# A change to a kernel

A Trainium2 kernel in raw Bass. Each change is traced through the code before it is run; then its result is given, and at the end why.

## The inputs

From the reference program:

~~~python
kernel_name = 'mk_audio_tower_d2_tok_aud1d768_r4_823f70'
~~~

The reference program's inputs, by name, type and shape:

~~~text
x: float32 [16, 40000]
L0_tok_mel_filters: float32 [40, 51]
L0_tok_dct: float32 [13, 40]
L0_tok_w_proj: float32 [13, 192]
L0_tok_b_proj: float32 [192]
L0_attn_w_qkv: float32 [192, 576]
L0_attn_w_proj: float32 [192, 192]
L0_attn_b_proj: float32 [192]
L0_ffn_Wr: float32 [192, 8]
L0_ffn_br: float32 [8]
L0_ffn_Wgu: float32 [8, 192, 384]
L0_ffn_bgu: float32 [8, 384]
L0_ffn_Wd: float32 [8, 192, 192]
L0_ffn_bd: float32 [8, 192]
L1_attn_w_qkv: float32 [576, 192]
L1_attn_b_qkv: float32 [576]
L1_attn_w_proj: float32 [192, 192]
L1_attn_b_proj: float32 [192]
L1_attn_projection: float32 [64, 16]
L1_ffn_router_w: float32 [16, 192]
L1_ffn_w1: float32 [192, 3072]
L1_ffn_w2: float32 [3072, 192]
~~~

## The kernel

This version passes the check below. Parts that the changes do not touch are left out, as marked.

~~~python
from contextlib import ExitStack
import numpy as np
import concourse.bass as bass
from concourse import mybir
F32 = mybir.dt.float32
ALU = mybir.AluOpType
ACT = mybir.ActivationFunctionType
AX = mybir.AxisListType
B = 16
P = 125
N = 2 * P
G = 2 * B
C = 192
HEADS = 12
DH = C // HEADS
VW = DH + 1
FRAME = 100
BINS = FRAME // 2 + 1
MELS = 40
MFCC = 13
TOPK = 100
E0 = 8
# ... lines 23 to 25 left out
M = 64
EPS_LN = 1e-5
EPS_LOG = 1e-6
EPS_RELU = 1e-3
ALPHA = 1.702
LIMIT = 7.0
BIG = 3.0e38
CH = 2 * N
NCH = B * N // CH
ROUNDS = (TOPK + 7) // 8
WINDOW = 16
AIM = TOPK - WINDOW // 2 - 0.5
GUESS = 0.2833 / 2.7
FULL = 1024.0
SHIFT = (WINDOW - 0.5) / 2
EDGE = (WINDOW / 2) ** 2 - ((WINDOW - 1) / 2) ** 2
SLOPE = 1.0 / (2.7 * 193.2)
FAR = 4096.0
UH = 4
UT = 2 * UH
UNITS = 3 * B
UB = 6
class Chain:
    def __init__(self, eng, sem):
        self.eng, self.sem, self.k = eng, sem, 0
    def start(self):
        self.eng.sem_clear(self.sem)
        self.k = 0
    def mark(self, ins):
        self.k += 1
        ins.then_inc(self.sem, 1)
    def settle(self):
        if self.k:
            self.wait()
    def wait(self, but=0):
        self.eng.wait_ge(self.sem, self.k - but)
    def link(self, ins):
        self.mark(ins)
        self.wait()
def ge(eng, sem, value):
    if isinstance(value, int) and value <= 0:
        return
    eng.wait_ge(sem, value)
def batches(eng, body):
    body(0, 0, True, False)
    body(1, 1, False, False)
    with eng.Fori(2, B - 2, 2) as i:
        body(i, 0, False, False)
        body(i + 1, 1, False, False)
    body(B - 2, 0, False, False)
    body(B - 1, 1, False, True)
def unit(b, g, p, k):
    n = g - k
    bb, gg, pp = b + n // 3, n % 3, (p + n // 3) % 2
    if isinstance(bb, int) and not 0 <= bb < B:
        return None
    return bb, gg, pp, 3 * bb + gg, 3 * pp + gg
def qk_slot(u):
    return u[4] % 2
n_par = qk_slot
X_AT = 40
LG_AT = 41
COMB_AT = 46
UP_AT = 47
DOWN_AT = UP_AT + 3
END_AT = UP_AT + 15
CN_AT = END_AT + 3
CX_AT = CN_AT + 1
CQ_AT = CX_AT + 1
CF_AT = CQ_AT + 2
CC_AT = CF_AT + 6
CO_AT = CC_AT + 1
CT_AT = CO_AT + 1
CP_AT = CT_AT + 1
CEND_AT = CP_AT + 1
SLOTS = 12 * (B - 1) + CEND_AT + 1
GUS, DNS = 3, 4
RING = 4
def slots():
    for T in range(SLOTS):
        yield T, T // 12, T // 4 % 3, T % 4, T // 12 % 2
def at_slot(T, offset):
    b, rest = divmod(T - offset, 12)
    return b if rest == 0 and 0 <= b < B else None
def m0_at(T, offset):
    b, t = divmod(T - offset, 12)
    return (b, t) if 0 <= b < B else None
def has(b):
    return not isinstance(b, int) or 0 <= b < B
def build(nc, d, out):
    with ExitStack() as ctx:
        def sb(name, shape):
            return ctx.enter_context(nc.sbuf_tensor(name, shape, F32))
        def sem(name):
            return ctx.enter_context(nc.semaphore(name))
        bank = [ctx.enter_context(nc.psum_tensor(f"bank{i}", [128, 512], F32)) for i in range(8)]
# ... lines 122 to 128 left out
        at = [0]
        def phase():
            at[0] = 0
        def own(shape, area=arena):
            n = int(np.prod(shape[1:]))
            at[0] += n
            assert at[0] <= area.shape[1], (at[0], area.shape)
            v = area[0:shape[0], at[0] - n:at[0]]
            names = "abcde"[:len(shape) - 1]
            if len(names) == 1:
                return v
            sizes = {k: x for k, x in zip(names, shape[1:])}
            return v.rearrange(f"p ({' '.join(names)}) -> p {' '.join(names)}", **sizes)
# ... lines 142 to 153 left out
        sums = [sb(f"sums{i}", [P, 2, 6]) for i in range(3)]
# ... lines 155 to 157 left out
        mv = [sb(f"mv{i}", [P, G, 2]) for i in range(4)]
        std = sb("std", [P, G, 1])
        rstd = [sb(f"rstd{i}", [P, G, 1]) for i in range(4)]
        xn = sb("xn", [P, 2, 2, 256])
        xT = sb("xT", [128, 2, 2, N])
# ... lines 163 to 174 left out
        T_LO, Y_LO, T_HI, Y_HI = range(4)
# ... lines 176 to 194 left out
        side = ctx.enter_context(nc.sbuf_tensor("side", [P, 2, 3 * UT], mybir.dt.int32))
        lost = ctx.enter_context(nc.sbuf_tensor("lost", [1, 1], mybir.dt.int32))
        badi = ctx.enter_context(nc.sbuf_tensor("badi", [1, 1], mybir.dt.int32))
# ... lines 198 to 219 left out
        rows = nc.dram_tensor("comb_rows", [2, E0, N], F32, kind="Internal").ap()
# ... lines 221 to 238 left out
        loaded = {n: sem("ld_" + n) for n in ("tok", "a", "b", "c", "d")}
# ... lines 240 to 279 left out
        ring_set = [sem(f"ring_set{i}") for i in range(RING)]
        up_ps = [sem("up_ps0"), sem("up_ps1")]
        gate_set, u_set, tanh_set = sem("gate_set"), sem("u_set"), sem("tanh_set")
        gc_set, act_set = sem("gc_set"), sem("act_set")
        gelu_set = sem("gelu_set")
        hid_set = [sem("hid_set0"), sem("hid_set1")]
        down_ps = [sem("down_ps0"), sem("down_ps1")]
        stored = [sem("stored_even"), sem("stored_odd")]
        cq_ps, cq_set = sem("cq_ps"), sem("cq_set")
        cv_ps, cv_set = sem("cv_ps"), sem("cv_set")
        f_ps, f_set = sem("f_ps"), sem("f_set")
        ctx_ps, ctx_set = sem("ctx_ps"), sem("ctx_set")
        co_ps = sem("co_ps")
        block = ctx.enter_context(nc.Block())
        LOADS = {
            "tok": ["dct", "wtok", "dft", "mel2"],
            "a": ["iota", "ident", "a_qk", "a_v", "a_p"],
            "b": ["b_r", "b_bg", "b_bu", "b_bd"],
            "c": ["c_qk", "c_v", "c_bd", "c_p"],
            "d": ["d_r", "d_1", "d_2"],
        }
        n_loads = {k: 16 * len(v) for k, v in LOADS.items()}
        n_loads["tok"] += 32
        n_loads["c"] += 48
        MO = {0: dict(ph=1, E=E0, load="b"), 1: dict(ph=3, E=E1, load="d")}
        def ring_value(b, s):
            return 64 * b + (16, 32, 64)[s // RING]
        @block.sync
        def _(sp):
            def load_up(n):
                ge(sp, up_ps[0], n + 1 - GUS)
                s = n % 12
                for i, name in enumerate(("b_g", "b_u")):
                    sp.dma_start(wgu[:, n % GUS, i, :, :],
                                 d[name][:, :, 128 * s:128 * s + 128]).then_inc(wgu_set[n % GUS], 16)
            def load_down(n):
                ge(sp, down_ps[0], n + 1 - DNS)
                sp.dma_start(wdn[:, n % DNS, :], d["b_d"][:, n % 12, :]).then_inc(wdn_set[n % DNS], 16)
            def spread_rows(b):
                dr = rows[b % 2]
                sp.wait_ge(ct_set[0], b + 1)
                ge(sp, gc_set, 12 * (b - 1))
                sp.dma_start(dr, combT[0:E0, b % 2, :]).then_inc(row_set[0], 16)
                sp.wait_ge(row_set[0], 16 * (b + 1))
                for s in range(T0):
                    n = 12 * b + s
                    ge(sp, gc_set, n + 1 - RING)
                    dst = ring[:, s % RING, :]
                    if s < E0:
                        sp.dma_start(dst, dr[s:s + 1, :].to_broadcast([128, N])).then_inc(ring_set[s % RING], 16)
                    else:
                        for lo in (0, 1):
                            e = 2 * (s - E0) + lo
                            sp.dma_start(dst[64 * lo:64 * lo + 64, :],
                                         dr[e:e + 1, :].to_broadcast([64, N])).then_inc(ring_set[s % RING], 16)
                    if n + 2 < 12 * B:
                        load_up(n + 2)
                    if n + 1 < 12 * B:
                        load_down(n + 1)
            sp.dma_start(frames, d["frames"]).then_inc(loaded["tok"], 16)
            for k in ("tok", "a", "b", "c", "d"):
                if k == "d":
                    load_up(0)
                    load_up(1)
                    load_down(0)
                    for b in range(B):
                        spread_rows(b)
                    sp.wait_ge(h_set["B"], B)
                if k == "tok":
                    sp.dma_start(mel_tok[MELS:MELS + 1, :], d["btok"]).then_inc(loaded["tok"], 16)
                for name in LOADS[k]:
                    sp.dma_start(w[name][:], d[name]).then_inc(loaded[k], 16)
                if k == "c":
                    bias, of = w["c_bqk"], d["c_bqk"]
                    sp.dma_start(bias[:, 0:4], of).then_inc(loaded[k], 16)
                    sp.dma_start(bias[64:128, 4:8], of[0:64, :]).then_inc(loaded[k], 16)
                    sp.dma_start(bias[0:64, 4:8], of[64:128, :]).then_inc(loaded[k], 16)
        @block.gpsimd
        def _(pool):
            pool.memset(lge, 1.0)
            pool.memset(ones_col[:], 1.0)
            pool.memset(c_log[:], EPS_LOG)
            pool.memset(c_ln[:], EPS_LN)
            pool.memset(vaug[:], 1.0)
            pool.memset(vc[:], 1.0)
            pool.memset(cbd[:], 0.0)
            pool.memset(lg[:], -BIG)
            pool.memset(carrier[0:1, 1:4], 0.0)
            pool.memset(t8[:], -BIG).then_inc(consts_set, 1)
            def spread(b, p):
                pool.wait_ge(row_set[1], (b + 1) * 16)
                ge(pool, hid_set[1], (b - 1) * 12)
                pool.tensor_tensor(carrier[0:1, 1:2], carrier[0:1, 2:3], carrier[0:1, 2:3], ALU.add)
                ins = pool.partition_broadcast(cbcs[:, p, :, :].rearrange("q e n -> q (e n)"), crows)
                ins.then_inc(bc_set, 1)
            def body(b, p, first, last):
                if first:
                    spread(0, 0)
                if not last:
                    spread(b + 1, 1 - p)
            batches(pool, body)
        @block.tensor
        def _(pe):
            ident = w["ident"]
            def two_k(dst, lhs, rhs):
                for t in (0, 1):
                    ins = pe.matmul(dst, lhs(t), rhs(t), start=t == 0, stop=t == 1)
                return ins
            def transposes(src, dst):
                for t in (0, 1):
                    for half in (0, 1):
                        ins = pe.transpose(dst[:, t * N + half * P:t * N + half * P + P],
                                           src[:, half, 128 * t:128 * t + 128], ident[0:P, 0:P])
                return ins
            def x_transpose(ph, b, p, src=None):
                pe.wait_ge(xn_set[ph], b + 1)
                transposes(xn[:, p, :, :] if src is None else src, bank[0]).then_inc(xt_ps[ph], 1)
            def token_major(dst, b, p, wt, n, src=xT):
                for half in (0, 1):
                    ins = two_k(dst[0:P, half * n:half * n + n],
                                lambda t: src[:, p, t, half * P:half * P + P],
                                lambda t: wt[:, t, :])
                return ins
            pe.wait_ge(loaded["tok"], n_loads["tok"])
            pe.wait_ge(consts_set, 1)
            pe.matmul(bank[5][0:MELS, 0:C], w["dct"][:], w["wtok"][:],
                      start=True, stop=True).then_inc(w_tok_ps, 1)
            for c in range(NCH + 2):
                if c < NCH:
                    ge(pe, sq_set, c - 1)
                    pe.matmul(bank[c % 2][0:2 * BINS, 0:CH], w["dft"][:],
                              frames[:, c * CH:(c + 1) * CH], start=True, stop=True).then_inc(dft_ps, 1)
                if 1 <= c <= NCH:
                    k = c - 1
                    pe.wait_ge(sq_set, k + 1)
                    ge(pe, log_set, k)
                    pe.matmul(bank[4][0:MELS, 0:CH], w["mel2"][:], sq[:, k % 2, :],
                              start=True, stop=True).then_inc(mel_ps, 1)
                if c >= 2:
                    k = c - 2
# ... lines 420 to 427 left out
                    ins.then_inc(tok_ps, 1)
            pe.wait_ge(loaded["a"], n_loads["a"])
            pe.wait_ge(under_set, 1)
            def a_qk(u):
                b, g, p, n, _ = u
                pe.wait_ge(xt_set[0], b + 1)
                ge(pe, qk_set, n)
                ge(pe, bad_read, n - 5)
                for i in (0, 1):
                    ins = two_k(bank[1][:, i * N:(i + 1) * N],
                                lambda t: w["a_qk"][:, t, g, i, :],
                                lambda t: xT[:, p, t, :])
                ins.then_inc(qk_ps, 1)
            def a_v(b, p):
                pe.wait_ge(xt_set[0], min(b + 2, B))
                token_major(bank[0], b, p, w["a_v"], C).then_inc(v_ps, 1)
            def a_scores(u, s):
                n = u[3]
                if s == 0:
                    pe.wait_ge(qk_set, n + 1)
                ge(pe, s_set, UH * n + s)
                r = 32 * s
                for half in (0, 1):
                    ins = pe.matmul(bank[2][0:P, half * (N + 1):(half + 1) * (N + 1)],
                                    qk[r:r + DH, qk_slot(u), 0, half * P:half * P + P],
                                    qk[r:r + DH, qk_slot(u), 1, :], start=True, stop=True)
                ins.then_inc(s_ps, 1)
            def a_flag(n):
                pe.wait_ge(bad_set, n + 1)
                ge(pe, bad_read, n)
                pe.wait_ge(qk_set, min(n + 6, UNITS))
                pe.matmul(bank[1][0:1, 2 * N:2 * N + 1], bad[:], ones_col[0:P, :],
                          start=True, stop=True).then_inc(bad_ps, 1)
            def a_pt(u, s):
                n = u[3]
                pe.wait_ge(p_set, UH * n + s + 1)
                ge(pe, pt_set, UH * n + s)
                for kh in (0, 1):
                    for half in (0, 1):
                        ins = pe.transpose(
                            bank[3][0:P, kh * N + half * P:kh * N + half * P + P],
                            p_sb[:, s % 2, half, kh * P:kh * P + P], ident[0:P, 0:P])
                ins.then_inc(pt_ps, 1)
            def a_pv(u, s):
# ... lines 472 to 482 left out
                ins.then_inc(pv_ps, 1)
            def o_transpose(k, b, dst):
                pe.wait_ge(o_set[k], b + 1)
                transposes(o_sb[:], dst).then_inc(ot_ps[k], 1)
            def project(k, b, dst, wp):
                pe.wait_ge(ot_set[k], b + 1)
                for half in (0, 1):
                    ins = two_k(dst[0:P, half * C:(half + 1) * C],
                                lambda t: oT[:, t, half * P:half * P + P],
                                lambda t: wp[:, t, :])
                ins.then_inc(proj_ps[k], 1)
            def a_proj(b):
                project(0, b, bank[0], w["a_p"])
            def route(m, b, p):
                E = MO[m]["E"]
                pe.wait_ge(xt_set[MO[m]["ph"]], b + 1)
                if m == 0:
                    token_major(bank[0], b, p, w["b_r"], E, xTb).then_inc(lg_ps[0], 1)
                else:
                    ge(pe, ct_set[1], b)
                    token_major(bank[4], b, p, w["d_r"], E).then_inc(lg_ps[1], 1)
            def comb_transpose(m, b, p):
                pe.wait_ge(comb_set[m], b + 1)
                E = MO[m]["E"]
                for half in (0, 1):
                    ins = pe.transpose(bank[4 * m][0:E, 64 + half * P:64 + half * P + P],
                                       comb[:, half, 0:E], ident[0:P, 0:P])
                ins.then_inc(ct_ps[m], 1)
            def m0_up(b, s):
                n = 12 * b + s
                pe.wait_ge(wgu_set[n % GUS], 32 * (n // GUS + 1))
                ge(pe, u_set, n)
                for i in (0, 1):
                    ins = two_k(bank[5][:, i * N:(i + 1) * N],
                                lambda t: wgu[:, n % GUS, i, t, :], lambda t: xTb[:, b % 2, t, :])
                ins.then_inc(up_ps[0], 1)
            def m0_down(b, s):
                D = bank[6]
# ... lines 521 to 536 left out
            def c_qk(b, i):
                if i == 0:
                    pe.wait_ge(xt_set[2], b + 1)
                    ge(pe, h_set["C"], b)
                else:
                    pe.wait_ge(cq_set, 4 * b + 2)
                for tile in (0, 1):
                    at = (0, 128, C, 256)[2 * i + tile]
                    ins = two_k(bank[7][:, tile * N:(tile + 1) * N],
                                lambda t: w["c_qk"][:, t, at:at + 128], lambda t: xTc[:, t, :])
                ins.then_inc(cq_ps, 1)
            def c_v(b):
                pe.wait_ge(xt_set[2], b + 1)
                pe.wait_ge(bad_read, min(3 * b + 13, UNITS))
                for half in (0, 1):
                    ins = two_k(bank[1][0:P, half * C:half * C + C],
                                lambda t: xTc[:, t, half * P:half * P + P], lambda t: w["c_v"][:, t, :])
                ins.then_inc(cv_ps, 1)
            def c_feature(b, u):
# ... lines 556 to 559 left out
                F = bank[7]
# ... lines 561 to 575 left out
            def c_ctx(b):
                pe.wait_ge(f_set, 6 * b + 6)
                pe.wait_ge(cv_set, b + 1)
                for t in range(HEADS // 2):
                    for half in (0, 1):
                        ins = pe.matmul(bank[7][:, t * 2 * VW:(t + 1) * 2 * VW],
                                        kp[:, half, 128 * t:128 * t + 128],
                                        vc[:, half, 2 * t:2 * t + 2, :],
                                        start=half == 0, stop=half == 1)
                ins.then_inc(ctx_ps, 1)
            def c_out(b):
                pe.wait_ge(ctx_set, b + 1)
                for half in (0, 1):
                    for t in range(HEADS // 2):
                        at = (half * HEADS + 2 * t) * VW
                        ins = pe.matmul(bank[7][0:P, at:at + 2 * VW],
                                        qp[:, t, half * P:half * P + P], cbd[:, t, :],
                                        start=True, stop=True)
                ins.then_inc(co_ps, 1)
            x_transpose(0, 0, 0)
            a_qk(unit(0, 0, 0, 0))
            pe.wait_ge(loaded["b"], n_loads["b"])
            pe.wait_ge(loaded["c"], n_loads["c"])
            pe.wait_ge(bd2_set, 1)
            for T, i, g, s, p in slots():
# ... lines 601 to 629 left out
                if step:
# ... lines 631 to 633 left out
                    elif t < 8:
                        c_feature(b, t - 2)
                    elif t == 8:
                        c_ctx(b)
                    elif t == 9:
                        c_out(b)
                    elif t == 10:
                        o_transpose(1, b, bank[7])
                    else:
                        project(1, b, bank[7], w["c_p"])
                if was[0]:
                    a_pv(*was)
                b = at_slot(T, LG_AT)
                if b is not None:
                    route(0, b, b % 2)
                b = at_slot(T, CX_AT)
                if b is not None:
                    pe.wait_ge(dl_set[0], min(b + 3, B))
                    x_transpose(2, b, b % 2, xnb)
                if g == 1 and s == 3 and has(i + 1):
                    ge(pe, v_set, i)
                    ge(pe, dl_set[0], i - 2)
                    ge(pe, xt_set[2], i - 4)
                    x_transpose(0, i + 1, 1 - p)
                if g == 2 and s == 0 and has(i):
                    ge(pe, dl_set[0], i - 2)
                    a_v(i, p)
                if g == 2 and s == 3 and has(i - 2):
                    ge(pe, ct_set[0], i - 2)
                    pe.wait_ge(v_set, min(i + 1, B))
                    o_transpose(0, i - 2, bank[0])
                step = m0_at(T, UP_AT)
                if step:
                    m0_up(*step)
            def m1_up(b, p, s):
                ge(pe, gelu_set, 12 * b + s - 2)
                for i in (0, 1):
                    at = 128 * (2 * s + i)
                    ins = two_k(bank[1 + s % 3][:, i * N:(i + 1) * N],
                                lambda t: w["d_1"][:, t, at:at + 128], lambda t: xT[:, p, t, :])
                ins.then_inc(up_ps[1], 1)
            def m1_down(b, p, s):
                D = bank[5 + p]
                if s == 0:
                    ge(pe, h_set["D"], b - 1)
                pe.wait_ge(hid_set[1], 12 * b + s + 1)
                for i in (0, 1):
                    for half in (0, 1):
                        ins = pe.matmul(D[0:P, half * C:(half + 1) * C],
                                        hid[:, s % 2, i, half * P:half * P + P], w["d_2"][:, 2 * s + i, :],
                                        start=(s == 0 and i == 0 and half == 0),
                                        stop=(s == 11 and i == 1), skip_group_check=True)
                ins.then_inc(down_ps[1], 1)
            def moe():
                pe.wait_ge(loaded["d"], n_loads["d"])
                def body(b, p, first, last):
                    if first:
                        x_transpose(3, 0, 0)
                        route(1, 0, 0)
                        comb_transpose(1, 0, 0)
                    for s in range(12):
                        m1_up(b, p, s)
                        if s >= 2:
                            m1_down(b, p, s - 2)
                        elif not first:
                            m1_down(b - 1, 1 - p, 10 + s)
                        if not last:
                            if s == 1:
                                x_transpose(3, b + 1, 1 - p)
                            if s == 2:
                                route(1, b + 1, 1 - p)
                            if s == 6:
                                comb_transpose(1, b + 1, 1 - p)
                batches(pe, body)
                m1_down(B - 1, 1, 10)
                m1_down(B - 1, 1, 11)
            moe()
        @block.scalar
        def _(sc):
            sc.wait_ge(consts_set, 1)
            for c in range(NCH + 1):
                if c < NCH:
                    sc.wait_ge(dft_ps, c + 1)
                    ge(sc, mel_ps, c - 1)
                    sc.activation(sq[:, c % 2, :], bank[c % 2][0:2 * BINS, 0:CH],
                                  ACT.Square).then_inc(sq_set, 1)
                if c >= 1:
                    k = c - 1
                    sc.wait_ge(mel_ps, k + 1)
                    ge(sc, tok_ps, k - 1)
                    sc.activation(lge[0:MELS, k % 2, :], bank[4][0:MELS, 0:CH], ACT.Ln,
                                  bias=c_log[0:MELS, :]).then_inc(log_set, 1)
            def norm_std(ph):
                sc.wait_ge(stat_set[ph], B)
                sc.activation(std[:], mv[ph][:, :, 1:2], ACT.Sqrt, bias=c_ln[0:P, :]).then_inc(std_set[ph], 1)
            def x_copy(ph, b, p, users, dst=xT):
                sc.wait_ge(xt_ps[ph], b + 1)
                for s, v in users:
                    ge(sc, s, v)
                sc.copy(dst[:, p, 0, :], bank[0][:, 0:N])
                sc.copy(dst[:, p, 1, :], bank[0][:, N:2 * N]).then_inc(xt_set[ph], 1)
            def o_copy(k, b, src):
                sc.wait_ge(ot_ps[k], b + 1)
                if k == 0:
                    ge(sc, proj_ps[1], b - 3)
                else:
                    sc.wait_ge(proj_ps[0], min(b + 4, B))
                sc.copy(oT[:, 0, :], src[:, 0:N])
                sc.copy(oT[:, 1, :], src[:, N:2 * N]).then_inc(ot_set[k], 1)
            norm_std(0)
            def a_qk(u):
                n = u[3]
                sc.wait_ge(qk_ps, n + 1)
                ge(sc, s_ps, UH * (n - 1))
                sc.copy(qk[:, qk_slot(u), 0, 0:N], bank[1][:, 0:N])
                sc.activation(qk[:, qk_slot(u), 1, 0:N], bank[1][:, N:2 * N], ACT.Copy,
                              accum_out=qk[:, qk_slot(u), 1, N:N + 1]).then_inc(qk_set, 1)
            def a_v(b, p):
                sc.wait_ge(v_ps, b + 1)
                ge(sc, pv_ps, 12 * (b - 1))
                for half in (0, 1):
                    ins = sc.copy(vaug[:, p, half, :, 0:DH],
                                  bank[0][0:P, half * C:(half + 1) * C].rearrange("p (a d) -> p a d", a=HEADS))
                ins.then_inc(v_set, 1)
            def a_s(u, s):
                n, ub = u[3:]
                if s == 0:
                    ge(sc, p_set, UH * (n - 5))
                sc.wait_ge(s_ps, UH * n + s + 1)
                sc.copy(s_sb[:, ub, 2 * s:2 * s + 2, :].rearrange("p t n -> p (t n)"),
                        bank[2][0:P, 0:2 * (N + 1)]).then_inc(s_set, 1)
# ... lines 765 to 785 left out
            def a_pt(u, s):
                n = u[3]
                sc.wait_ge(pt_ps, UH * n + s + 1)
                ge(sc, pv_ps, UH * n + s - 1)
                sc.copy(pT[:, s % 2, :, :].rearrange("p g n -> p (g n)"),
                        bank[3][0:P, 0:2 * N]).then_inc(pt_set, 1)
            def a_exp(u, s):
                n, ub = u[3:]
                ge(sc, p_set, UH * n + s - 1)
                for half in (0, 1):
                    t = 2 * s + half
                    ins = sc.activation(e_sb[:, s % 2, half, :], s_sb[:, ub, t, 0:N], ACT.Exp,
                                        bias=nmx[:, ub, t:t + 1], scale=float(DH) ** -0.5)
                ins.then_inc(e_set, 1)
            x_copy(0, 0, 0, [])
            a_qk(unit(0, 0, 0, 0))
            def ct_copy(m, b, p):
                E = MO[m]["E"]
                sc.wait_ge(ct_ps[m], b + 1)
                ge(sc, row_set[m], 16 * (b - 1))
                if m == 0:
                    ge(sc, down_ps[0], 12 * (b - 1))
                sc.copy(combT[0:E, p, :], bank[4 * m][0:E, 64:64 + N]).then_inc(ct_set[m], 1)
            def send_row(b, p):
                sc.wait_ge(ct_set[1], b + 1)
                ge(sc, bc_set, b)
                sc.dma_start(crows, combT[0:E1, p, :]).then_inc(row_set[1], 16)
            def store(b, p):
                sc.wait_ge(h_set["D"], b + 1)
                sc.dma_start(out[b], osb[:, p, :, :]).then_inc(stored[p], 16)
            def r_exp(m, b):
                E = MO[m]["E"]
                sc.wait_ge(dl_set[m], b + 1)
                sc.activation(el[:, :, 0:E], dl[:, :, 0:E], ACT.Exp).then_inc(el_set[m], 1)
            def b_std(b):
                sc.wait_ge(stat_set[1], b + 1)
                ge(sc, rstd_set[1], b)
                sc.activation(std[:, 2 * b:2 * b + 2, :], mv[1][:, 2 * b:2 * b + 2, 1:2], ACT.Sqrt,
                              bias=c_ln[0:P, :]).then_inc(std_set[1], 1)
            def c_std(b):
                sc.wait_ge(stat_set[2], b + 1)
                sc.activation(std[:, 2 * b:2 * b + 2, :], mv[2][:, 2 * b:2 * b + 2, 1:2], ACT.Sqrt,
                              bias=c_ln[0:P, :]).then_inc(std_set[2], 1)
            def c_x_copy(b):
                sc.wait_ge(xt_ps[2], b + 1)
                ge(sc, cq_ps, 2 * b)
                ge(sc, cv_ps, b)
                sc.copy(xTc[:, 0, :], bank[0][:, 0:N])
                sc.copy(xTc[:, 1, :], bank[0][:, N:2 * N]).then_inc(xt_set[2], 1)
            def c_qk(b, i):
                sc.wait_ge(cq_ps, 2 * b + i + 1)
                ge(sc, f_ps, 6 * b)
                for tile in (0, 1):
                    sc.activation(qT[:, i, tile, :], bank[7][:, tile * N:(tile + 1) * N], ACT.Identity,
                                  bias=bhalf[:, (0, 1, 2, 7)[2 * i + tile]:(1, 2, 3, 8)[2 * i + tile]],
                                  scale=float(DH) ** -0.25).then_inc(cq_set, 1)
            def c_v(b):
                sc.wait_ge(cv_ps, b + 1)
                ge(sc, ctx_ps, b)
                for half in (0, 1):
                    ins = sc.copy(vc[:, half, :, 0:DH],
                                  bank[1][0:P, half * C:(half + 1) * C].rearrange("p (a d) -> p a d", a=HEADS))
                ins.then_inc(cv_set, 1)
            def m0_tanh(b, s):
                n = 12 * b + s
                sc.wait_ge(gate_set, n + 1)
                ge(sc, act_set, n - 1)
                sc.activation(tanh[:, s % 2, :], gate[:, s % 2, :], ACT.Tanh,
                              scale=ALPHA / 2).then_inc(tanh_set, 1)
            sc.wait_ge(bhalf_set, 1)
            for T, i, g, s, p in slots():
# ... lines 857 to 896 left out
                if b is not None:
                    x_copy(1, b, b % 2, [(up_ps[0], 12 * (b - 1))], xTb)
                b = at_slot(T, LG_AT + 1)
                if b is not None:
                    r_exp(0, b)
                if g == 1 and s == 3 and has(i + 1):
                    x_copy(0, i + 1, 1 - p, [(v_ps, i), (qk_ps, 3 * i)])
                b = at_slot(T, COMB_AT)
                if b is not None:
                    ct_copy(0, b, b % 2)
                step = m0_at(T, UP_AT + 1)
                if step:
                    m0_tanh(*step)
            def moe():
                norm_std(3)
                def body(b, p, first, last):
                    if first:
                        x_copy(3, 0, 0, [])
                        r_exp(1, 0)
                        ct_copy(1, 0, 0)
                        send_row(0, 0)
                    for s in range(12):
                        sc.wait_ge(up_ps[1], 12 * b + s + 1)
                        ge(sc, hid_set[1], 12 * b + s - 1)
                        sc.activation(gl[:, s % 2, :, :].rearrange("p i n -> p (i n)"),
                                      bank[1 + s % 3][:, 0:2 * N],
                                      ACT.Gelu_apprx_tanh).then_inc(gelu_set, 1)
                        if s == 9 and not first:
                            store(b - 1, 1 - p)
                        if not last:
                            if s == 1:
                                x_copy(3, b + 1, 1 - p, [(up_ps[1], 12 * b)])
                            if s == 3:
                                r_exp(1, b + 1)
                            if s == 6:
                                ct_copy(1, b + 1, 1 - p)
                                send_row(b + 1, 1 - p)
                batches(sc, body)
            moe()
            store(B - 1, 1)
            for p in (0, 1):
                sc.wait_ge(stored[p], 8 * B)
        @block.vector
        def _(dv):
            dv.memset(xn[:, :, :, C:256], 0.0)
            dv.memset(xnb[:, :, C:256], 0.0)
            dv.memset(o_sb[:, :, C:256], 0.0)
            dv.drain()
            dv.memset(xn[:, :, :, C:C + 1], 1.0)
            dv.memset(xnb[:, :, C:C + 1], 1.0)
            dv.memset(o_sb[:, :, C:C + 1], 1.0).then_inc(under_set, 1)
            dv.wait_ge(consts_set, 1)
            stats = Chain(dv, stat_step)
            def carry():
                dv.memset(carrier[0:1, 0:1], 0.0)
            def statistics(ph, b):
                for half in (0, 1):
                    stats.mark(dv.bn_stats(st6[:, half, :], hb[:, half, :]))
                stats.wait()
                for half in (0, 1):
                    stats.mark(dv.bn_aggr(mvb[:, half, :], st6[:, half, :]))
                stats.wait()
                dv.tensor_copy(mv[ph][:, bass.ds(2 * b, 2), :], mvb[:]).then_inc(stat_set[ph], 1)
            def norm_rstd(ph):
                dv.wait_ge(std_set[ph], 1)
                dv.reciprocal(rstd[ph][:], std[:]).then_inc(rstd_set[ph], 1)
                dv.wait_ge(rstd_set[ph], 1)
            def normalise(ph, b, p):
                ge(dv, xt_ps[ph], b - 1)
                for half in (0, 1):
                    g = 2 * b + half
                    ins = dv.tensor_scalar(xn[:, p, half, 0:C], h[:, g, :], mv[ph][:, g, 0:1],
                                           rstd[ph][:, g, :], ALU.subtract, ALU.mult)
                ins.then_inc(xn_set[ph], 1)
            def add_to_h(ph, b, acc, ready, value, hs):
                dv.wait_ge(ready, value)
                hv = h[:, 2 * b:2 * b + 2, :].rearrange("p g c -> p (g c)")
                dv.tensor_tensor(hv, hv, acc[0:P, 0:2 * C], ALU.add).then_inc(hs, 1)
                stats.start()
                dv.wait_ge(hs, b + 1)
                ge(dv, stat_set[ph], b)
                for half in (0, 1):
                    stats.mark(dv.bn_stats(sums[ph - 1][:, half, :], h[:, 2 * b + half, :]))
                stats.wait()
                for half in (0, 1):
                    ins = dv.bn_aggr(mv[ph][:, 2 * b + half, :], sums[ph - 1][:, half, :])
                ins.then_inc(stat_set[ph], 1)
            dv.wait_ge(w_tok_ps, 1)
            dv.tensor_copy(mel_tok[0:MELS, :], bank[5][0:MELS, 0:C]).then_inc(w_tok_set, 1)
            for k in range(NCH):
                dv.wait_ge(tok_ps, k + 1)
                for j in (0, 1):
                    stats.start()
                    stats.link(dv.tensor_copy(hb[:].rearrange("p g c -> p (g c)"), bank[6 + j][0:P, 0:2 * C]))
                    dv.tensor_copy(h[:, 4 * k + 2 * j:4 * k + 2 * j + 2, :], hb[:]).then_inc(tok_set, 1)
                    statistics(0, 2 * k + j)
            dv.wait_ge(loaded["b"], n_loads["b"])
            dv.wait_ge(loaded["c"], n_loads["c"])
            dv.tensor_scalar(bhalf[:], w["c_bqk"][:], float(DH) ** -0.25, None, ALU.mult).then_inc(bhalf_set, 1)
            dv.tensor_scalar(bup1[:], w["b_bu"][:], 1.0, None, ALU.add).then_inc(bup1_set, 1)
            dv.tensor_scalar(bd2[:], w["b_bd"][:], 2.0, None, ALU.mult).then_inc(bd2_set, 1)
            norm_rstd(0)
            flag = dv.alloc_register("flag")
            top, full = Chain(dv, top_step), Chain(dv, full_step)
            scale = float(DH) ** -0.5
            def a_steps(b, g, p):
# ... lines 1003 to 1010 left out
                begun = period - 1
                dv.wait_ge(start_set, min(begun, UNITS) if isinstance(b, int) else begun)
                ge(dv, step_set, period - 2)
                carry()
                top.settle()
                top.start()
                def flat(x):
                    return x.rearrange("p k t -> p (k t)")
# ... lines 1019 to 1038 left out
            def a_start_and_rank(u, r):
# ... lines 1040 to 1060 left out
                if u:
                    top.mark(dv.memset(end[:, Y_LO, :], FAR))
                    top.mark(dv.memset(end[:, Y_HI, :], -FAR))
                    top.wait(but=5 if r else 2)
                    top.mark(dv.scalar_tensor_tensor(way, s_sb[:, ub, :, N], -1.0 / N, mx, ALU.mult, ALU.add))
                if r:
                    top.wait(but=3 if u else 0)
                    top.mark(dv.tensor_scalar(tied[:, four + two:2 * four], tied[:, four:four + two], 0.0, None,
                                              ALU.is_equal, ALU.add, accum_out=ties[:]))
# ... lines 1070 to 1073 left out
                if u:
                    top.wait(but=3 if r else 0)
                    top.mark(dv.scalar_tensor_tensor(first, way, GUESS - 1.0, mx, ALU.mult, ALU.add))
                    top.mark(dv.tensor_scalar(nmx[:, ub, :], mx, -scale, None, ALU.mult))
                if r:
                    top.wait(but=2 if u else 0)
                    top.mark(dv.tensor_scalar(spots[:], places, limit, None, ALU.is_ge, ALU.add, accum_out=outside))
                if u:
                    top.wait(but=2 if r else 1)
                    top.mark(dv.scalar_tensor_tensor(end[:, T_LO, :], way, -FAR * SLOPE, first, ALU.mult, ALU.add))
                if r:
                    top.wait(but=1 if u else 0)
                    ge(dv, bad_ps, nr)
                    dv.scalar_tensor_tensor(bad[:], outside, FULL, ties[:],
                                            ALU.mult, ALU.add).then_inc(bad_set, 1)
                if u:
                    top.wait()
                    dv.scalar_tensor_tensor(end[:, T_HI, :], way, FAR * SLOPE, first,
                                            ALU.mult, ALU.add).then_inc(start_set, 1)
            def a_flag(u):
                n = u[3]
                dv.wait_ge(bad_ps, n + 1)
                dv.tensor_copy(badi[:], bank[1][0:1, 2 * N:2 * N + 1]).then_inc(bad_read, 1)
            def a_load_flag(u):
                dv.wait_ge(bad_read, u[3] + 1)
                dv.reg_load(flag, badi[0:1, 0:1])
# ... lines 1100 to 1127 left out
            def a_hot(u):
                m = n_par(u)
                top.settle()
                top.start()
                top.link(dv.tensor_tensor(hot[:], w["iota"][:].rearrange("p (o i) -> p o i", o=1).to_broadcast([P, UT, 16]),
                                          rank[:, m, :].rearrange("p (t o) -> p t o", o=1).to_broadcast([P, UT, 16]),
                                          ALU.is_equal))
# ... lines 1135 to 1151 left out
            def a_picked(u, s):
                top.wait()
                top.mark(dv.tensor_tensor(picked, hot[:, 2 * s - 2:2 * s + 2, :], m16, ALU.mult))
            def a_thresholds(u, s):
                top.wait()
                top.mark(dv.tensor_reduce(kth[:, 2 * s - 2:2 * s + 2], picked, AX.X, ALU.add))
            def a_keep(u, s):
                n, ub = u[3:]
                top.wait()
                dv.wait_ge(e_set, UH * n + s + 1)
                ge(dv, pt_ps, UH * n + s - 1)
                for half in (0, 1):
                    t = 2 * s + half
                    ins = dv.scalar_tensor_tensor(p_sb[:, s % 2, half, :], s_sb[:, ub, t, 0:N],
                                                  kth[:, t:t + 1], e_sb[:, s % 2, half, :],
                                                  ALU.is_ge, ALU.mult)
                ins.then_inc(p_set, 1)
            def divide(k, b, src, ready, value):
                dv.wait_ge(ready, value)
                if k == 0:
                    ge(dv, ot_ps[1], b - 3)
                else:
                    dv.wait_ge(ot_ps[0], min(b + 4, B))
                v = src[0:P, 0:2 * HEADS * VW].rearrange("p (g a w) -> p g a w", g=2, a=HEADS)
                dv.reciprocal(rsum[:], v[:, :, :, DH:VW]).then_inc(rsum_set[k], 1)
                dv.wait_ge(rsum_set[k], b + 1)
                dv.tensor_tensor(o_sb[:, :, 0:C].rearrange("p g (a d) -> p g a d", a=HEADS), v[:, :, :, 0:DH],
                                 rsum[:].to_broadcast([P, 2, HEADS, DH]),
                                 ALU.mult).then_inc(o_set[k], 1)
            normalise(0, 0, 0)
            top.start()
# ... lines 1183 to 1185 left out
            def router(m, b, steps):
                E = MO[m]["E"]
# ... lines 1188 to 1197 left out
                dv.tensor_tensor(dl[:, :, 0:E], lg[:, :, 0:E], r8[:, :, 0:1].to_broadcast([P, 2, E]),
                                 ALU.subtract).then_inc(dl_set[m], 1)
                for half in (0, 1):
                    steps.mark(dv.match_replace(rep[:, half, 0:16], best[:, half, :], lg[:, half, 0:16], BIG))
                steps.wait()
            def router_weights(m, b, steps):
                E = MO[m]["E"]
# ... lines 1205 to 1214 left out
                dv.tensor_tensor(comb[:, :, 0:E], em[:, :, 0:E],
                                 rden[:].to_broadcast([P, 2, E]), ALU.mult).then_inc(comb_set[m], 1)
            def b_normalise(b):
                dv.wait_ge(std_set[1], b + 1)
                ge(dv, xt_ps[1], b)
                ge(dv, xt_ps[2], b - 2)
                dv.reciprocal(rstd[1][:, 2 * b:2 * b + 2, :], std[:, 2 * b:2 * b + 2, :]).then_inc(rstd_set[1], 1)
                dv.wait_ge(rstd_set[1], b + 1)
                for half in (0, 1):
                    g = 2 * b + half
                    ins = dv.tensor_scalar(xnb[:, half, 0:C], h[:, g, :], mv[1][:, g, 0:1],
                                           rstd[1][:, g, :], ALU.subtract, ALU.mult)
                ins.then_inc(xn_set[1], 1)
            def c_normalise(b):
                dv.wait_ge(std_set[2], b + 1)
                dv.wait_ge(xt_ps[1], min(b + 3, B))
                dv.reciprocal(rstd[2][:, 2 * b:2 * b + 2, :], std[:, 2 * b:2 * b + 2, :]).then_inc(rstd_set[2], 1)
                dv.wait_ge(rstd_set[2], b + 1)
                for half in (0, 1):
                    g = 2 * b + half
                    ins = dv.tensor_scalar(xnb[:, half, 0:C], h[:, g, :], mv[2][:, g, 0:1],
                                           rstd[2][:, g, :], ALU.subtract, ALU.mult)
                ins.then_inc(xn_set[2], 1)
            def c_feature(b, u):
                dv.wait_ge(f_ps, 6 * b + u + 1)
                F = bank[7]
# ... lines 1241 to 1246 left out
                else:
                    if u == 3:
                        ge(dv, ctx_ps, b)
                    dst, src = kp[:, (u - 3) // 2, 0:512], F[0:P, 0:512]
                dv.tensor_scalar(dst, src, 0.0, EPS_RELU, ALU.max, ALU.add).then_inc(f_set, 1)
            def c_context(b):
                dv.wait_ge(ctx_ps, b + 1)
                ge(dv, co_ps, b)
                v = bank[7][:, 0:HEADS * VW].rearrange("q (t i w) -> q t i w", t=HEADS // 2, i=2)
                for i in (0, 1):
                    ins = dv.tensor_copy(cbd[64 * i:64 * i + 64, :, i * VW:(i + 1) * VW],
                                         v[64 * i:64 * i + 64, :, i, :])
                ins.then_inc(ctx_set, 1)
            def m0_first(b, s):
                n = 12 * b + s
                U = bank[5]
                dv.wait_ge(up_ps[0], n + 1)
                ge(dv, gc_set, n - 1)
                ge(dv, tanh_set, n - 1)
                dv.tensor_scalar(gate[:, s % 2, :], U[:, 0:N], w["b_bg"][:, s:s + 1], LIMIT,
                                 ALU.add, ALU.min).then_inc(gate_set, 1)
                ge(dv, hid_set[0], n - 1)
                dv.tensor_scalar(up[:, s % 2, :], U[:, N:2 * N], bup1[:, s:s + 1], LIMIT + 1.0,
                                 ALU.add, ALU.min).then_inc(u_set, 1)
            def m0_weigh(b, s):
                n = 12 * b + s
                dv.wait_ge(gate_set, n + 1)
                dv.wait_ge(ring_set[s % RING], ring_value(b, s))
                ge(dv, act_set, n - 1)
                dv.tensor_tensor(gc[:, s % 2, :], gate[:, s % 2, :], ring[:, s % RING, :],
                                 ALU.mult).then_inc(gc_set, 1)
            def m0_act(b, s):
                n = 12 * b + s
                dv.wait_ge(tanh_set, n + 1)
                dv.wait_ge(gc_set, n + 1)
                ge(dv, hid_set[0], n - 1)
                dv.scalar_tensor_tensor(act[:, s % 2, :], tanh[:, s % 2, :], 1.0, gc[:, s % 2, :],
                                        ALU.add, ALU.mult).then_inc(act_set, 1)
            def m0_hidden(b, s):
                n = 12 * b + s
                dv.wait_ge(act_set, n + 1)
                dv.wait_ge(u_set, n + 1)
                ge(dv, down_ps[0], n - 1)
                dv.scalar_tensor_tensor(hid0[:, s % 2, :], up[:, s % 2, :], 1.0 - LIMIT,
                                        act[:, s % 2, :], ALU.max, ALU.mult).then_inc(hid_set[0], 1)
            routing = Chain(dv, rt_step)
            for T, i, g, s, p in slots():
# ... lines 1294 to 1359 left out
            def m1_hidden(b, p, s):
                dv.wait_ge(gelu_set, 12 * b + s + 1)
                ge(dv, down_ps[1], 12 * b + s - 1)
                if s == 0:
                    dv.wait_ge(bc_set, b + 1)
                if s < 4:
                    c = cbcs[:, p, 2 * s:2 * s + 2, :]
                else:
                    c = cbcs[:, p, 4 + s:5 + s, :].to_broadcast([128, 2, N])
                dv.tensor_tensor(hid[:, s % 2, :, :], gl[:, s % 2, :, :], c, ALU.mult).then_inc(hid_set[1], 1)
            def finish(b, p):
                dv.wait_ge(down_ps[1], 12 * b + 12)
                ge(dv, stored[p], 8 * (b - p))
                dv.tensor_tensor(osb[:, p, :, :].rearrange("p g c -> p (g c)"),
                                 h[:, bass.ds(2 * b, 2), :].rearrange("p g c -> p (g c)"),
                                 bank[5 + p][0:P, 0:2 * C], ALU.add).then_inc(h_set["D"], 1)
            def moe():
                norm_rstd(3)
                steps = Chain(dv, rt_step)
                def body(b, p, first, last):
                    if first:
                        normalise(3, 0, 0)
# ... lines 1382 to 1397 left out
def _pack(a, bias=None):
    z = np.zeros((256, a.shape[1]), a.dtype)
    z[:a.shape[0]] = a
    if bias is not None:
        z[a.shape[0]] = bias
    return z.reshape(2, 128, -1).transpose(1, 0, 2)
def _dft():
    n = np.arange(FRAME)
    window = 0.54 - 0.46 * np.cos(2.0 * np.pi * n / (FRAME - 1))
    angle = 2.0 * np.pi * np.outer(n, np.arange(BINS)) / FRAME
    return [(f(angle) * window[:, None]).astype(np.float32) for f in (np.cos, np.sin)]
def _moe_order():
    e = np.arange(E0)[:, None] * C
    return np.concatenate([(e + np.arange(128)).ravel(), (e + np.arange(128, C)).ravel()])
def kernel(x, L0_tok_mel_filters, L0_tok_dct, L0_tok_w_proj, L0_tok_b_proj, L0_attn_w_qkv,
# ... lines 1413 to 1426 left out
    a["iota"] = np.tile(np.arange(16, dtype=np.float32), (P, 1))
# ... lines 1428 to 1461 left out
    for name, v in a.items():
        arrays["in_" + name] = np.ascontiguousarray(v)
        aps[name] = nc.dram_tensor("in_" + name, v.shape, F32, kind="ExternalInput").ap()
    y = nc.dram_tensor("out_h", (B, P, 2, C), F32, kind="ExternalOutput").ap()
# ... lines 1466 to 1469 left out
~~~

## The check

Each version is built for the chip and then run in the instruction-level simulator with its race detector on. The run must end, and the outputs must be finite and agree with the reference within bounds. A version can fail by a data race, a semaphore race, a deadlock, NaN or inf, wrong values, a read of memory that it has not written, or a refusal by the build. The simulator fills memory that was never written with NaN and refuses most reads of bytes that still belong to an earlier tile. The race detector takes semaphore waits and drains, with what follows from them, as order. Queue order serves between TensorE's matmuls and transposes, except in the row-tile case below; on another engine it does not order a compute instruction's write after an earlier compute instruction's read, whatever the distance. It also counts as data races, when nothing orders them, two engines on one PSUM bank and 32-partition quadrant, reads included; two matmuls from different row tiles of one tiling mode into one bank and quadrant; and two Pool instructions in which different Q7 cores both read or both write the same 16 partitions, the cores being counted from each operand's start partition. A wait on an engine's compute instruction covers its earlier compute instructions. Most reads of SBUF or PSUM bytes last written under another tensor's name are refused, padding included.

## Change 1, to the kernel above

~~~diff
--- before.py
+++ after.py
@@ -301,7 +301,10 @@
         n_loads = {k: 16 * len(v) for k, v in LOADS.items()}
         n_loads["tok"] += 32
         n_loads["c"] += 48
+        n_loads["d"] += 32
         MO = {0: dict(ph=1, E=E0, load="b"), 1: dict(ph=3, E=E1, load="d")}
+        def m1_bank(s):
+            return bank[(1, 2, 3, 7)[s % 4]]
         def ring_value(b, s):
             return 64 * b + (16, 32, 64)[s // RING]
         @block.sync
@@ -348,7 +351,15 @@
                 if k == "tok":
                     sp.dma_start(mel_tok[MELS:MELS + 1, :], d["btok"]).then_inc(loaded["tok"], 16)
                 for name in LOADS[k]:
-                    sp.dma_start(w[name][:], d[name]).then_inc(loaded[k], 16)
+                    if name == "d_1":
+                        dst, of = w["d_1"], d["d_1"]
+                        sp.dma_start(dst[:, 0, :], of[:, 0, :]).then_inc(loaded[k], 16)
+                        for lo in (0, 1):
+                            half = dst[64 * lo:64 * lo + 64, 1, :].rearrange("p (t i n) -> p t i n", i=2, n=128)
+                            sp.dma_start(half[:, :, lo, :], of[0:64, 1, :].rearrange(
+                                "p (t i n) -> p t i n", i=2, n=128)[:, :, lo, :]).then_inc(loaded[k], 16)
+                    else:
+                        sp.dma_start(w[name][:], d[name]).then_inc(loaded[k], 16)
                 if k == "c":
                     bias, of = w["c_bqk"], d["c_bqk"]
                     sp.dma_start(bias[:, 0:4], of).then_inc(loaded[k], 16)
@@ -665,13 +676,23 @@
                 step = m0_at(T, UP_AT)
                 if step:
                     m0_up(*step)
-            def m1_up(b, p, s):
-                ge(pe, gelu_set, 12 * b + s - 2)
-                for i in (0, 1):
-                    at = 128 * (2 * s + i)
-                    ins = two_k(bank[1 + s % 3][:, i * N:(i + 1) * N],
-                                lambda t: w["d_1"][:, t, at:at + 128], lambda t: xT[:, p, t, :])
-                ins.then_inc(up_ps[1], 1)
+            def m1_up(b, p, j):
+                ge(pe, gelu_set, 12 * b + 2 * j - 2)
+                X, Y = (m1_bank(2 * j + x) for x in (0, 1))
+                def product(U, x, i, k):
+                    tile = 4 * j + 2 * x + i
+                    lo = 0 if k == 0 else 64 * i
+                    hi = 128 if k == 0 else lo + 64
+                    return pe.matmul(U[:, i * N:(i + 1) * N], w["d_1"][lo:hi, k, 128 * tile:128 * tile + 128],
+                                     xT[lo:hi, p, k, :], start=k == 0 and i == 0, stop=k == 1,
+                                     skip_group_check=True)
+                for U, x in ((X, 0), (Y, 1)):
+                    for i in (0, 1):
+                        product(U, x, i, 0)
+                product(Y, 1, 0, 1)
+                product(X, 0, 1, 1)
+                product(X, 0, 0, 1).then_inc(up_ps[1], 1)
+                product(Y, 1, 1, 1).then_inc(up_ps[1], 1)
             def m1_down(b, p, s):
                 D = bank[5 + p]
                 if s == 0:
@@ -691,18 +712,19 @@
                         x_transpose(3, 0, 0)
                         route(1, 0, 0)
                         comb_transpose(1, 0, 0)
-                    for s in range(12):
-                        m1_up(b, p, s)
-                        if s >= 2:
-                            m1_down(b, p, s - 2)
-                        elif not first:
-                            m1_down(b - 1, 1 - p, 10 + s)
+                    for j in range(6):
+                        m1_up(b, p, j)
+                        for s in (2 * j - 2, 2 * j - 1):
+                            if s >= 0:
+                                m1_down(b, p, s)
+                            elif not first:
+                                m1_down(b - 1, 1 - p, 12 + s)
                         if not last:
-                            if s == 1:
+                            if j == 0:
                                 x_transpose(3, b + 1, 1 - p)
-                            if s == 2:
+                            if j == 1:
                                 route(1, b + 1, 1 - p)
-                            if s == 6:
+                            if j == 3:
                                 comb_transpose(1, b + 1, 1 - p)
                 batches(pe, body)
                 m1_down(B - 1, 1, 10)
@@ -919,7 +941,7 @@
                         sc.wait_ge(up_ps[1], 12 * b + s + 1)
                         ge(sc, hid_set[1], 12 * b + s - 1)
                         sc.activation(gl[:, s % 2, :, :].rearrange("p i n -> p (i n)"),
-                                      bank[1 + s % 3][:, 0:2 * N],
+                                      m1_bank(s)[:, 0:2 * N],
                                       ACT.Gelu_apprx_tanh).then_inc(gelu_set, 1)
                         if s == 9 and not first:
                             store(b - 1, 1 - p)
@@ -967,6 +989,9 @@
                     g = 2 * b + half
                     ins = dv.tensor_scalar(xn[:, p, half, 0:C], h[:, g, :], mv[ph][:, g, 0:1],
                                            rstd[ph][:, g, :], ALU.subtract, ALU.mult)
+                    if ph == 3:
+                        ins = dv.tensor_scalar(xn[:, p, half, C:256], h[:, g, 128:C], mv[ph][:, g, 0:1],
+                                               rstd[ph][:, g, :], ALU.subtract, ALU.mult)
                 ins.then_inc(xn_set[ph], 1)
             def add_to_h(ph, b, acc, ready, value, hs):
                 dv.wait_ge(ready, value)
~~~

### Trace

1. The hunks in order.
 - `n_loads["d"] += 32`, and `m1_bank(s)`, which picks banks 1, 2, 3, 7 by `s % 4`.
 - SP: `d_1` is loaded by three DMAs on `loaded["d"]`. One is the k=0 slab; two put rows 0:64 of the k=1 slab into partitions 0:64 (i=0 tiles) and 64:128 (i=1 tiles).
 - PE `m1_up(b, p, j)`: two steps at once, with banks X and Y, four K=128 matmuls, then four K=64 matmuls; `up_ps[1]` is raised twice.
 - PE `body`: six trips of `j`, two `m1_down` each; transpose, route and comb_transpose sit at j = 0, 1, 3.
 - ACT: Gelu reads `m1_bank(s)`.
 - DVE `normalise`: for phase 3 it also writes `xn[:, p, half, C:256]` from `h[:, g, 128:C]`.

2. Load count. `LOADS["d"]` has three names, so the old total is 48 and the new one is 80. The DMAs emitted are one for `d_r`, three for `d_1` and one for `d_2`, which is 5 * 16 = 80. PE waits `loaded["d"]` at `n_loads["d"]`, the full total, so the wait means all five landed.

3. Are the bytes of `d_1` that PE reads all written? For k=1, i=0 PE reads partitions 0:64 at tile `4*j + 2*x`, an even tile; the view `(t i n)` with lo=0 writes the even tiles there. For i=1 it reads partitions 64:128 at odd tiles, written by lo=1. With j=5, x=1, i=1 the tile is 23, columns 2944:3072, the last t=11, i=1. The partitions left unwritten in the k=1 slab are never read. Both the source and the destination take partitions from dim 0.

4. Does the second half of `xT` match? `xn` columns 192:256 are 64 wide and so is `h[:, g, 128:192]`. `transposes` takes columns 128:256 for t=1, so xT partitions 0:64 at k=1 hold channels 128:192 and partitions 64:128 hold the same channels again. Row 64 used to hold the constant 1. `token_major(... w["d_r"], E)` still contracts all 128 rows, so rows 64:128 of the k=1 slab of `d_r` must be zero, and `d_1` may have no bias row. `kernel`, where both are packed, is partly left out. This stays open and is not counted as a fault.

5. Order of the DVE writes. The increment of `xn_set[3]` sits on the last added tensor_scalar of half 1, which covers the earlier ones. `ge(dv, xt_ps[ph], b - 1)` stands before both writes and protects the slot against the transposes that read it.

6. Is the bank rotation safe? For b=0: j=0 uses banks 1, 2; j=1 uses 3, 7; j=2 uses 1, 2 again. At j=2 the wait is `gelu_set >= 2`, which means Gelus 0 and 1, the readers of banks 1 and 2, are done. At j=3 it is 4, for Gelus 2 and 3 on banks 3 and 7. At b=1, j=0 it is 10, for Gelus 8 and 9 on banks 1 and 2; 12 is a multiple of 4, so the rotation continues. Bank 7 was last used by the C stage. `norm_std(3)` waits `stat_set[3]` at B, raised after `add_to_h` has read the C projection, and PE reaches `m1_up` after `route(1, 0, 0)`, which waits `xt_set[3]`. The other banks of this stage are 0, 4, 5 and 6.

7. Does the new order of PE block? Middle trip, b=1, j=3: up needs Gelu count 12+4, so Gelus through s=3. Gelu 3 needs `hid_set[1] >= 14`, hidden through s=1, which needs down_ps 12, the end of b=0. Those downs were issued at j=0. Then down 4 needs hidden 4, whose Gelu has its up from j=2. On the last trip, j=5, the downs are 8 and 9; 10 and 11 follow in the next body or after `batches`. The DVE `body` is left out, so its positions for router and normalise are not traced; the printed waits show no cycle.

8. Accumulation flags in one bank. For X, (i=0, k=0) has `start=True` and clears the bits of the bank; (i=1, k=0) has start False and overwrites cleared columns 250:500; the k=1 products add. In values this is sound, as no second start falls in the bank before its Gelu.

9. Row tiles of the K=64 products. Written out for b=0, j=0, with X = bank 1 and Y = bank 2:
 - `product(Y, 1, 0, 1)`: rows 0:64, bank 2, columns 0:250.
 - `product(X, 0, 1, 1)`: rows 64:128, bank 1, columns 250:500.
 - `product(X, 0, 0, 1)`: rows 0:64, bank 1, columns 0:250.
 - `product(Y, 1, 1, 1)`: rows 64:128, bank 2, columns 250:500.
 Each has an output of 128 partitions, so all four quadrants are written. Does anything stand between the second and third? They are adjacent, with no wait between them. Their row tiles differ (start 64 and start 0, both 64 tall, one tiling mode), and both write bank 1 in every quadrant.

10. Do disjoint columns or queue order rescue it? The Trainium skill's PSUM page says different row tiles may not access the same bank at the same time, and that two such writes of one tiling mode into one bank and quadrant raise the collision error; columns do not matter, since the rule goes by bank and quadrant. The check's queue order between TensorE instructions excludes row tiles. The third product follows the first in row tile 0, but that first one is no order against the second, in row tile 64. The pair in bank 2 (first and fourth) also has no wait between its members. By contrast `a_scores`, which changes row tile by `r = 32 * s` into bank 2, has `ge(pe, s_set, UH * n + s)` before each step.

11. Is the K=128 to K=64 change a fault too? Those are different tiling modes, so the row-tile clause does not name them. The `up_ps[1]` increment on `product(X, 0, 0, 1)` covers the earlier X products for the Gelu of step 2j; Y's last product raises the count for 2j+1. ACT reading X while PE writes Y concerns two banks.

12. Weighing. Load counts, the duplicated channels, bank rotation and semaphore values hold on the printed lines; the packing of `d_r` is unseen. The adjacent products in bank X from row tiles 64 and 0 are unordered on every trip of every batch, starting with the first `m1_up`. The forecast is a data race in PSUM between row tiles.

Verdict before the run: it fails with a data race (chance of passing: 7 in 100).

### Result

The version failed with a data race.

~~~text
PsumBankConflict: PSUM bank conflict (core 0): PE WRITE(bank1) and the earlier PE WRITE(bank1) both use PSUM bank 1, partitions 0-31, and nothing orders them: the earlier instruction is PE instruction #4753 and engine PE is only synchronized with PE instructions through #4745. PSUM collision: two Tensor Engine matmuls from different row tiles (stationary operands at SBUF partitions 64 and 0, tiling mode 64x128) write the same PSUM bank quadrant (partitions 0-127 and 0-127) without ordering. The PE array runs different row tiles of one tiling mode concurrently; on trn2 this is NRT error 1004 (PSUM_COLLISION) at 4 or more fp32 columns per matmul and silently wrong sums at 1-2 columns.
Prior Instruction I-8862 :  PE Matmult out=[dt.float32@bank1_set+250:[[512, 128], [1, 250]]] in=[dt.float32@xT_set+64250:[[1000, 64], [1, 250]], dt.float32@late_set+691328:[[10752, 64], [1, 128]]] start_tensor_calc=False stop_tensor_calc=True tile_size=(64, 128) tile_position=(64, 0) 
Current Instruction I-8863 :  PE Matmult out=[dt.float32@bank1_set:[[512, 128], [1, 250]]] in=[dt.float32@xT_set+250:[[1000, 64], [1, 250]], dt.float32@late_set+3072:[[10752, 64], [1, 128]]] start_tensor_calc=False stop_tensor_calc=True tile_size=(64, 128) tile_position=(0, 0)  update:S[up_ps1]++1
~~~

## Trying a fix

Steps 9 and 10 found this fault. The message's I-8862 is `product(X, 0, 1, 1)` at tile_position (64, 0), and I-8863 is `product(X, 0, 0, 1)` at (0, 0), both on bank1. Tying the row tile to `x` instead of `i` gives each bank one row tile and keeps the pairing across banks.

~~~diff
--- before.py
+++ after.py
@@ -356,7 +356,7 @@
                         sp.dma_start(dst[:, 0, :], of[:, 0, :]).then_inc(loaded[k], 16)
                         for lo in (0, 1):
-                            half = dst[64 * lo:64 * lo + 64, 1, :].rearrange("p (t i n) -> p t i n", i=2, n=128)
+                            half = dst[64 * lo:64 * lo + 64, 1, :].rearrange("p (t i n) -> p t i n", i=2, n=256)
                             sp.dma_start(half[:, :, lo, :], of[0:64, 1, :].rearrange(
-                                "p (t i n) -> p t i n", i=2, n=128)[:, :, lo, :]).then_inc(loaded[k], 16)
+                                "p (t i n) -> p t i n", i=2, n=256)[:, :, lo, :]).then_inc(loaded[k], 16)
                     else:
                         sp.dma_start(w[name][:], d[name]).then_inc(loaded[k], 16)
@@ -682,5 +682,5 @@
                 def product(U, x, i, k):
                     tile = 4 * j + 2 * x + i
-                    lo = 0 if k == 0 else 64 * i
+                    lo = 0 if k == 0 else 64 * x
                     hi = 128 if k == 0 else lo + 64
                     return pe.matmul(U[:, i * N:(i + 1) * N], w["d_1"][lo:hi, k, 128 * tile:128 * tile + 128],
@@ -690,7 +690,7 @@
                     for i in (0, 1):
                         product(U, x, i, 0)
+                product(X, 0, 0, 1)
                 product(Y, 1, 0, 1)
-                product(X, 0, 1, 1)
-                product(X, 0, 0, 1).then_inc(up_ps[1], 1)
+                product(X, 0, 1, 1).then_inc(up_ps[1], 1)
                 product(Y, 1, 1, 1).then_inc(up_ps[1], 1)
             def m1_down(b, p, s):
~~~

Banks 1 and 3 now get their K=64 products from row tile 0 alone, banks 2 and 7 from row tile 64 alone, so queue order serves within each bank. The loads split the 3072 columns as 6 * 2 * 256, which matches tile `4 * j + 2 * x + i`; five DMAs still give 80. What remains is unseen: a bias row in `d_r` or `d_1` would give wrong values, and the DVE `body` could deadlock. Chance of passing: 85 in 100.

The patched version passed the check.

The pass confirms that one row tile per bank closes the race, and that the regrouped load, the channel packing and the left-out DVE `body` agree with it; the patched version was not run on a chip. The patch cures the fault with no added wait. It keeps the K=64 pairing across banks X and Y and gives up no part of the change. The new product order was not tested apart from `64 * x`.

## Why change 1 failed

Two matmuls from different row tiles of one tiling mode may not write one bank and quadrant unordered, and disjoint columns do not help. The rule is in the check's description and in the Trainium skill's page "PSUM — Partial Sum Buffer".

Before the change both contraction slabs used all 128 rows, so every up product had the same row tile and queue order was enough.

A chip would be harmed: that page measures error 1004 at 4 or more fp32 columns per matmul, and these products write 250.

The trace in hindsight. Steps 9 and 10 decided it, before the run.

The recount holds: 5 * 16 = 80 loads; Gelu waits of 2 at j=2, 4 at j=3 and 10 at b=1, j=0; tile 23 at columns 2944:3072.

The run reported only the pair in bank 1. The second pair, bank 2's first and fourth k=1 products, is also gone from the patched version, where both use rows 64:128.

The doubt left open in step 4, the packing of `d_r` and `d_1`, is settled by the patched version, which keeps the duplicated channels and gave values within bounds. Step 6 rests partly on an unprinted `add_to_h` call, and step 7 on the left-out DVE `body`; the patched version keeps the same waits and bank rotation and passed.

To carry over. When a K=128 matmul is split into K=64 row tiles to run concurrently, list the start partition and the PSUM bank of each product. Writes from two row tiles of one tiling mode into one bank and quadrant need an order that the queue does not give, such as a wait or a drain between them, even at disjoint columns; giving each bank a single row tile removes the need.
